# A change to a kernel

A Trainium2 kernel in Tile. Each change is traced through the code before it is run; then its result is given, and at the end why.

## The inputs

From the reference program:

~~~python
kernel_name = 'mk_adj_preln_d4_adj_64_76e23d'
~~~

The reference program's inputs, by name, type and shape:

~~~text
x: float32 [16, 1024, 64]
adj: float32 [16, 1024, 1024]
nodemask: bool [16, 1024]
L0_gnn_t: float32 []
L0_gnn_W1: float32 [128, 64]
L0_gnn_b1: float32 [64]
L0_gnn_W2: float32 [64, 64]
L0_gnn_b2: float32 [64]
L0_gnn_E1: float32 [128, 64]
L0_gnn_be1: float32 [64]
L0_gnn_E2: float32 [64, 1]
L0_gnn_be2: float32 [1]
L2_gnn_W1: float32 [64, 128]
L2_gnn_b1: float32 [128]
L2_gnn_W2: float32 [128, 64]
L2_gnn_b2: float32 [64]
L3_gnn_W_neighbors: float32 [64, 64]
L3_gnn_W_self: float32 [64, 64]
L3_gnn_bias: float32 [1, 64]
~~~

## The kernel

This version passes the check below. Parts that the changes do not touch are left out, as marked.

~~~python
from contextlib import ExitStack
import concourse.bass as bass
import concourse.tile as tile
from concourse import mybir
from concourse._compat import with_exitstack
F32 = mybir.dt.float32
F16 = mybir.dt.float16
BF = mybir.dt.bfloat16
I32 = mybir.dt.int32
U16 = mybir.dt.uint16
U8 = mybir.dt.uint8
AF = mybir.ActivationFunctionType
ALU = mybir.AluOpType
AX = mybir.AxisListType
P = 128
C = 64
NB = 8
N = 1024
G = 32
L = 32
NCG = 16
NK = 6
NP = 4
T_THRESH = 10.0
F_ID, F_SW, F_ROW, F_LIDX, F_SGN, F_S2, F_RK, F_END = 0, 128, 380, 385, 386, 387, 403, 915
B_SW, B_SW2, B_LB, B_END = 0, 252, 504, 3576
H_ID, H_OFF, H_ONE, H_G, H_PI, H_END = 0, 128, 256, 384, 516, 1028
CAPS = (33, 19, 17, 15, 14, 13, 11, 10)
LOWS = (19, 17, 15, 14, 13, 11, 10, 3)
SIDES = (
# ... lines 31 to 39 left out
FINALS = ("S",) * NB
PLACES = 16
KW = N + 2
def _needed(cap, low):
    s = set()
    for m in range(low, cap + 1):
        for k in (1, 2, 3):
            s.add(k * (m - 1) // 4)
            s.add(-(-k * (m - 1) // 4))
    return sorted(s)
NEEDS = [_needed(cap, low) for cap, low in zip(CAPS, LOWS)]
QOFF = [sum(len(x) for x in NEEDS[:i]) for i in range(NB + 1)]
QT = QOFF[NB]
ROUNDS = [-(-cap // 8) for cap in CAPS]
LOFF = [8 * sum(ROUNDS[:i]) for i in range(NB + 1)]
LT = LOFF[NB]
E_ID, E_ONE, E_CAP, E_LOW, E_CN, E_Q = 0, 128, 256, 264, 272, 280
E_END = E_Q + QT
J_ID, J_BIG, J_OFF, J_ST, J_ROW, J_ONE, J_END = 0, 128, 256, 384, 1408, 2432, 2560
# ... lines 59 to 76 left out
        for i, j, _, _ in layer:
# ... lines 78 to 81 left out
def _boxes(items):
    left, out = set(items), []
    def moved(cells, d, m):
        return [(key, tuple(a + m * b for a, b in zip(v, d))) for key, v in cells]
    def grown(cells, d):
        cover, seen, m = list(cells), set(cells), 1
        more = moved(cells, d, m)
        while all(z in left and z not in seen for z in more):
            cover += more
            seen |= set(more)
            m += 1
            more = moved(cells, d, m)
        return cover, m
# ... lines 95 to 122 left out
def _program(cap, low, sides, final):
    kept = _network(cap, low)
    want, after = {w: "F" for w in _needed(cap, low)}, []
    for layer, side in zip(kept[::-1], sides[::-1]):
        after.append(dict(want))
        for i, j, _, _ in layer:
            want[i] = "S" if side in (0, 2) else "P"
            want[j] = "S" if side in (1, 2) else "P"
    at = {w: (0, w) for w in range(cap)}
    free, out = list(range(PLACES)), []
# ... lines 133 to 159 left out
        for to, w in taken:
            to[w] = given.pop(0) if given else (2, free.pop(0) if free else later.pop(0))
        free = sorted(free + later + [s for _, s in given])
        items = []
        for i, j, to in plans:
# ... lines 165 to 170 left out
        for _, _, to in plans:
# ... lines 172 to 182 left out
    return _spaced(out), [(x, dims) for _, x, dims in _boxes([((at[w][0],), (at[w][1], q))
                                                              for q, w in enumerate(_needed(cap, low))])]
def _slots(x, dims, z):
    out = [x[1][z]]
    for n, d in dims:
        out = [s + m * d[z] for s in out for m in range(n)]
    where = x[0][len(x[0]) - len(x[1]):] if len(x[0]) >= len(x[1]) else (x[0][0], x[0][0])
    return {(where[z], s) for s in out}
def _spaced(items):
    uses = [(_slots(x, d, 0), _slots(x, d, 1) | _slots(x, d, 2)) for x, d in items]
    before = [[i for i in range(j) if uses[i][0] & (uses[j][0] | uses[j][1]) or uses[i][1] & uses[j][0]]
              for j in range(len(items))]
# ... lines 195 to 205 left out
class _Op:
    __slots__ = ("engine", "cost", "issue", "outs", "ins", "delay", "table", "uses", "slack")
    def __init__(self, engine, cost, issue, outs, ins, delay=0.0, table=None, uses=None):
        self.engine, self.cost, self.issue, self.outs, self.ins = engine, cost, issue, outs, ins
        self.delay, self.table, self.uses, self.slack = delay, table, uses, None
class _Planner:
    slack = {"DVE": 0.8, "POOL": 2.0, "SP": 0.2}
    def __init__(self, tc):
        self.free, self.used, self.done, self.table = {}, {}, set(), None
        self.streams, self.banks = [], [[None, None] for _ in range(3)]
        self.tc, self.line, self.writer, self.readers = tc, [], {}, {}
    def add(self, rank, stream):
        self.streams.append([rank, len(self.streams), stream, None, None])
    def regions(self, ap):
        size = mybir.dt.size(ap.dtype)
        dims = list(ap.ap)
        if str(ap.space).endswith(bass.MemoryType.DRAM):
            lo = ap.offset
        else:
            step = dims[0][0]
            lo = ap.offset % step if step else ap.offset
            dims = dims[1:]
        starts = [lo]
        while len(dims) > 1 and dims[0][0] > sum((n - 1) * abs(s) for s, n in dims[1:]) and dims[0][1] <= 16:
            step, n = dims.pop(0)
            starts = [x + m * step for x in starts for m in range(n)]
        wide = sum((n - 1) * abs(s) for s, n in dims) + 1
        return [(ap.tensor.name, x * size, (x + wide) * size) for x in starts]
    def start(self, op):
        t = self.free.get(op.engine, 0.0)
        for aps, writes in ((op.ins, False), (op.outs, True)):
            for name, lo, hi in aps:
                for a, b, end, wrote, engine in self.used.get(name, ()):
                    if a < hi and lo < b and (writes or wrote):
                        if engine != op.engine:
                            end += (op.slack or self.slack.get(op.engine, 0.4)) if wrote else 0.12
                        elif engine == "DVE":
                            end += 0.115
                        t = max(t, end)
        return t
    def commit(self, op, t):
        if op.table and op.table != self.table:
            t += 1.3
            self.table = op.table
        end = t + op.cost
        self.free[op.engine] = end
        end += op.delay
        for aps, wrote in ((op.ins, False), (op.outs, True)):
            for name, lo, hi in aps:
                log = self.used.setdefault(name, [])
                if wrote:
                    log[:] = [x for x in log if not (lo <= x[0] and x[1] <= hi)]
                else:
                    log[:] = [x for x in log if x[3] or not (lo <= x[0] and x[1] <= hi and x[4] == op.engine)]
                log.append((lo, hi, end, wrote, op.engine))
        made = op.issue()
        if op.engine == "DVE":
            self.chain(op, made.ins)
    def chain(self, op, made):
        def needs(other, sync):
            kind = mybir.DependencyClass.Sync if sync else mybir.DependencyClass.NoSync
            self.tc.add_manual_dep(made, other.name, mybir.DependencyInfo(kind, mybir.DependencyReason.DATA),
                                   reason="order")
# ... lines 269 to 339 left out
        _, _, i, h = best
# ... lines 341 to 343 left out
    def release(self, bank):
        i, h, n = bank
        for k in range(2) if n == 2 else (h,):
            self.banks[i][k] = max(self.free.values(), default=0.0)
    def run(self):
        while True:
            moving = True
            while moving:
                before = len(self.done), sum(s[3] is not None for s in self.streams)
                for s in self.streams:
                    self.advance(s)
                self.streams = [s for s in self.streams if s[2] is not None or s[3] is not None]
                moving = before != (len(self.done), sum(s[3] is not None for s in self.streams))
            if not self.streams:
                return
            heads = {}
            for s in self.streams:
                if s[3] is not None:
                    heads.setdefault(s[3].engine, []).append((self.start(s[3]), s))
            assert heads, [s[4] for s in self.streams]
            best = None
            for these in heads.values():
                first = min(t for t, _ in these)
                t, s = min(((t, s) for t, s in these if t <= first + 0.02), key=lambda c: (c[1][0], c[1][1]))
                if best is None or t < best[0]:
                    best = (t, s)
            t, s = best
            op, s[3] = s[3], None
            self.commit(op, t)
@with_exitstack
def general_path(ctx: ExitStack, tc: tile.TileContext, t: dict, out: bass.AP):
    nc = tc.nc
    x_in, adj, nodemask = t["x"], t["adj"], t["nodemask"]
    B = x_in.shape[0]
    const = ctx.enter_context(tc.tile_pool(name="const", bufs=1))
    loads = ctx.enter_context(tc.tile_pool(name="loads", bufs=3))
    graph = ctx.enter_context(tc.tile_pool(name="graph", bufs=1))
    nodes = ctx.enter_context(tc.tile_pool(name="nodes", bufs=2))
    srt = ctx.enter_context(tc.tile_pool(name="srt", bufs=2))
    wpool = ctx.enter_context(tc.tile_pool(name="wpool", bufs=2))
    work = ctx.enter_context(tc.tile_pool(name="work", bufs=2))
    rows = ctx.enter_context(tc.tile_pool(name="rows", bufs=1))
    psum = ctx.enter_context(tc.tile_pool(name="psum", bufs=1, space=bass.MemoryType.PSUM))
    dram = ctx.enter_context(tc.tile_pool(name="dram", bufs=2, space=bass.MemoryType.DRAM))
    def bank(dt=F32):
        return psum.tile([P, 2048 // mybir.dt.size(dt)], dt, tag="t", name="pt", bufs=2)
    def big(shape, dt):
        return work.tile(shape, dt, tag="big", name="big", bufs=4)
    def mid(shape, dt):
        return work.tile(shape, dt, tag="mid", name="mid", bufs=4)
    cf = const.tile([P, F_END], F32, name="cf")
    nc.sync.dma_start(cf, t["cf"])
    cb = const.tile([P, B_END], BF, name="cb")
    nc.scalar.dma_start(cb, t["cb"])
    ch = const.tile([P, H_END], F16, name="ch")
# ... lines 399 to 407 left out
    def swin(table, o):
        return table[:, 124 - o:252 - o]
    sw_f, sw_b, sw_b256 = cf[:, F_SW:F_SW + 252], cb[:, B_SW:B_SW + 252], cb[:, B_SW2:B_SW2 + 252]
    eps = const.tile([P, 1], F32, name="eps")
    nc.vector.memset(eps, 1e-5)
    def weight(name, n):
        w = const.tile([n, t[name].shape[1]], F32, name=name)
        nc.gpsimd.dma_start(w, t[name])
        return w
    def column(name, n):
        w = const.tile([n, 1], F32, name=name)
        nc.gpsimd.dma_start(w, t[name].rearrange("(n o) -> n o", o=1))
        return w
    def along(name, src):
        w = const.tile([P, C], F32, name=name)
        nc.gpsimd.dma_start(w, bass.AP(tensor=src.tensor, offset=src.offset, ap=[[0, P], [1, C]]))
        return w[:, None, :].to_broadcast([P, NB, C])
# ... lines 425 to 430 left out
    mask8 = const.tile([B * NB, P], U8, name="mask8")
    nc.gpsimd.dma_start(mask8, nodemask.rearrange("b (i p) -> (b i) p", p=P))
    maskf = const.tile([B * NB, P], F32, name="maskf")
# ... lines 434 to 436 left out
    mask = const.tile([P, B, NB], F32, name="mask")
    nc.vector.tensor_copy(mask.rearrange("p b i -> p (b i)"), pm[:, :B * NB])
    def preln(x):
        ha = nodes.tile([P, NB, C + 1], F32, name="ha")
        s = nodes.tile([P, 4, NB], F32, name="stat")
        xc = mid([P, NB, C], F32)
        sq = mid([P, NB, C], F32)
        nc.vector.tensor_reduce(s[:, 0], x, AX.X, ALU.add)
        nc.vector.tensor_scalar(s[:, 1], s[:, 0], 1.0 / C, None, op0=ALU.mult)
        nc.vector.tensor_tensor(xc, x, s[:, 1, :, None].to_broadcast([P, NB, C]), ALU.subtract)
        nc.scalar.activation(sq, xc, AF.Square)
        nc.vector.tensor_reduce(s[:, 2], sq, AX.X, ALU.add)
        nc.scalar.activation(s[:, 3], s[:, 2], AF.Sqrt, bias=eps, scale=1.0 / C)
        nc.vector.reciprocal(s[:, 2], s[:, 3])
        nc.vector.tensor_tensor(xc, xc, s[:, 2, :, None].to_broadcast([P, NB, C]), ALU.mult)
        nc.vector.tensor_scalar(ha[:, :, :C], xc, 0.0, None, op0=ALU.max)
        nc.gpsimd.memset(ha[:, :, C:], 1.0)
        return ha
    def transposed(h, dst):
        for q in range(2):
            p = bank()
            for u in range(4):
                nc.tensor.transpose(p[:C, u * P:(u + 1) * P], h[:, 4 * q + u, :C], identf)
            nc.scalar.copy(dst[:, q * 512:(q + 1) * 512], p[:C, :])
    def messages(h, adjt, dst, p0):
        for q in range(2):
            p = bank()
            for j in range(NB):
                nc.tensor.matmul(p[p0:p0 + C, :], h[:, j, :C], adjt[:, j, q * 512:(q + 1) * 512],
                                 start=j == 0, stop=j == NB - 1)
            nc.scalar.copy(dst[:, q * 512:(q + 1) * 512], p[p0:p0 + C, :])
    def per_node(p, lhs, w):
        for i in range(NB):
            nc.tensor.matmul(p[:, i * C:(i + 1) * C], lhs[:, i * P:(i + 1) * P], w, start=True, stop=True)
        return p.rearrange("p (i c) -> p i c", c=C)
    def load_graph(b):
        adjt = graph.tile([P, NB, N], F32, name="adjt")
        validt = graph.tile([P, NB, N], F16, name="validt")
        rems = [work.tile([P, NB // 2, N], U8, tag="cd", name="rem") for _ in range(2)]
        for i in range(NB):
            a = loads.tile([P, N], F32, name="a")
# ... lines 478 to 492 left out
            si = nodes.tile([P, 2], I32, name="si")
            nc.vector.tensor_scalar(si[:, 0:1], cum[:, N - 1:N], 1.0, None, op0=ALU.add)
            nc.vector.tensor_scalar(si[:, 1:2], si[:, 0:1], 1, None, op0=ALU.arith_shift_right)
            sf = nodes.tile([P, 4], F32, name="sf")
# ... lines 497 to 515 left out
        deg = graph.tile([P, 3, NB], F32, name="deg")
# ... lines 517 to 536 left out
    def layer1(x, adjt):
        ha = preln(x)
        den = nodes.tile([P, NB], F32, name="den")
# ... lines 540 to 559 left out
    def network(key, pay):
        def exchange(a, b, lo, hi, pa, pb, plo, phi, shape):
# ... lines 562 to 566 left out
            m = srt.tile([P, 512], F16, name="sm", bufs=1)
            d = srt.tile([P, 512], F16, name="sd", bufs=1)
# ... lines 569 to 577 left out
        def fresh():
            return (srt.tile([P, 512], F32, name="sk"),
                    None if pay is None else srt.tile([P, 512], F16, name="sp"))
        def step(size, mirror):
            nonlocal key, pay
            h = size // 2
            k2, p2 = fresh()
            def halves(v):
                if v is None:
                    return None, None
                v = v.rearrange("p (u v) -> p u v", v=size)
                return v[:, :, :h], (v[:, :, size - 1:h - 1:-1] if mirror else v[:, :, h:])
            (a, b), (lo, hi), (pa, pb), (plo, phi) = map(halves, (key, k2, pay, p2))
            exchange(a, b, lo, hi, pa, pb, plo, phi, (512 // size, h))
            key, pay = k2, p2
# ... lines 593 to 611 left out
        key, pay = k2, p2
# ... lines 613 to 617 left out
    def rank_nodes(ha):
        key = srt.tile([P, 512], F32, name="sk")
# ... lines 620 to 627 left out
        key, order = network(key, pidx)
# ... lines 629 to 634 left out
        scratch = dram.tile([G, C, L], F32, name="scratch")
# ... lines 636 to 638 left out
        split = srt.tile([P, 3, NCG, L], BF, name="split", bufs=1)
# ... lines 640 to 643 left out
        key = srt.tile([P, 512], F32, name="sk")
        nc.vector.scalar_tensor_tensor(key, order, sgn, rkc, op0=ALU.mult, op1=ALU.add)
        key, _ = network(key, None)
# ... lines 647 to 659 left out
        buk = srt.tile([P, NB, NCG, 4], F16, name="buk", bufs=1)
        bits = srt.tile([P, NP, NB, NCG, 4], F16, name="bits", bufs=1)
# ... lines 662 to 672 left out
    def positions(validt):
        kb = rows.tile([P, NK, N], F16, name="kb")
        kr = rows.tile([P, 512], F16, name="kr")
        coef = rows.tile([P, 512], F32, name="coef")
# ... lines 677 to 696 left out
    def bucket_weights(cg, buk, bits):
        bk = buk[:, :, cg, None, :]
        oh = wpool.tile([P, NB, G + 1, 4], BF, name="oh")
        nc.vector.tensor_tensor(oh, bk.to_broadcast([P, NB, G + 1, 4]),
                                iota_g[:, None].to_broadcast([P, NB, G + 1, 4]), ALU.is_equal)
        below = wpool.tile([P, NB, G, 4], BF, name="below")
        nc.vector.tensor_tensor(below, bk.to_broadcast([P, NB, G, 4]),
                                iota_g[:, None, 1:].to_broadcast([P, NB, G, 4]), ALU.is_lt)
        edge = wpool.tile([P, NB, G, 4], BF, name="edge", bufs=1)
        nc.vector.tensor_tensor(edge, oh[:, :, 1:], oh[:, :, :G], ALU.subtract)
        pieces = [wpool.tile([P, NB, G, 4], BF, name="piece", bufs=5) for _ in range(NP)]
# ... lines 708 to 711 left out
        return [w.rearrange("p j g c -> p j (g c)") for w in kinds]
    def ts(o, a, s0, op0, s1=None, op1=None):
        if op1 is None:
            nc.vector.tensor_scalar(o, a, s0, None, op0=op0)
        else:
            nc.vector.tensor_scalar(o, a, s0, s1, op0=op0, op1=op1)
    SHR, AND = ALU.logical_shift_right, ALU.bitwise_and
    def bit_counts(w):
        c1, c2, c4, u = (rows.tile([P, 512], U16, name=n) for n in ("c1", "c2", "c4", "tmp"))
        tt = nc.vector.tensor_tensor
        ts(u, w, 1, SHR, 0x5555, AND)
        tt(c1, w, u, ALU.subtract)
        ts(u, c1, 2, SHR, 0x3333, AND)
        ts(c2, c1, 0x3333, AND)
        tt(c2, c2, u, ALU.add)
        ts(u, c2, 4, SHR)
        tt(c4, c2, u, ALU.add)
        ts(c4, c4, 0x0F0F, AND)
        return c1, c2, c4, u
    def select_bit(w0, w1, r):
        tt = nc.vector.tensor_tensor
        m, s, v = (rows.tile([P, 512], U16, name=n) for n in ("m", "s", "v"))
        def descend(n, first=False):
            tt(m, r, v, ALU.is_ge)
            tt(v, v, m, ALU.mult)
            tt(r, r, v, ALU.subtract)
            if first:
                ts(s, m, float(n), ALU.mult)
            else:
                ts(v, m, float(n), ALU.mult)
                tt(s, s, v, ALU.add)
        _, _, c4, u = bit_counts(w0)
# ... lines 744 to 749 left out
        top = rows.tile([P, 512], U16, name="top")
        ts(top, m, 16.0, ALU.mult)
        nc.vector.copy_predicated(w0, m, w1)
        c1, c2, c4, _ = bit_counts(w0)
        ts(v, c4, 15, AND)
        descend(8, first=True)
# ... lines 756 to 759 left out
        place = rows.tile([P, 512], BF, name="place", bufs=2)
        tt(place, s, top, ALU.add)
        return place
    def quantiles(ha, validt, split, buk, bits, kb, kr, coef):
        res = nodes.tile([P, NB, C], F32, name="res", bufs=1)
        for cgp in range(NCG // 2):
            acc = [psum.tile([P, 512], F32, name=n) for n in ("cu", "h0", "h1")]
            below_k = []
            for tl in range(4):
# ... lines 769 to 771 left out
                cd = work.tile([P, 2 + NP, 512], F16, name="cd")
                for i, w in enumerate(weights):
                    p = psum.tile([P, 512], F32, name="pg", bufs=2)
# ... lines 775 to 782 left out
                for k in range(NK):
                    pr = work.tile([P, 1 + NP, 512], BF, name="pr")
# ... lines 785 to 792 left out
            w0, w1, r = (rows.tile([P, 512], U16, name=n) for n in ("w0", "w1", "r"))
# ... lines 794 to 797 left out
            val = psum.tile([P, 512], F32, name="val")
            for tl in range(4):
                g, h = divmod(tl, 2)
                cg = 2 * cgp + g
                if h == 0:
                    tab = work.tile([P, 3, L, 4], BF, name="tab")
# ... lines 804 to 826 left out
            pv = p[:, :64].rearrange("p (f h g c) -> p f h g c", f=4, h=2, g=2)
            def part(v, h):
                v = v[:, 4 * h:4 * h + 4, :C].rearrange("p f (c g) -> p f g c", g=NCG)
                return v[:, :, 2 * cgp:2 * cgp + 2, :]
# ... lines 831 to 862 left out
    for b in range(B):
        x = nodes.tile([P, NB, C], F32, name="x")
# ... lines 865 to 872 left out
def direct_path(ctx: ExitStack, tc: tile.TileContext, t: dict, out: bass.AP, flag):
    nc = tc.nc
    x_in, adj, nodemask = t["x"], t["adj"], t["nodemask"]
    B = x_in.shape[0]
    const = ctx.enter_context(tc.tile_pool(name="const", bufs=1))
    keep = ctx.enter_context(tc.tile_pool(name="keep", bufs=1))
    psum = ctx.enter_context(tc.tile_pool(name="psum", bufs=1, space=bass.MemoryType.PSUM))
    dram = ctx.enter_context(tc.tile_pool(name="dram", bufs=1, space=bass.MemoryType.DRAM))
    def several(n, shape, dt, name, pool=keep):
        return [pool.tile(shape, dt, name=f"{name}{i}") for i in range(n)]
    cf = const.tile([P, E_END], F32, name="ef")
    nc.sync.dma_start(cf, t["ef"])
    ch = const.tile([P, J_END], F16, name="eh")
# ... lines 886 to 891 left out
    eps = const.tile([P, 1], F32, name="eps")
    nc.vector.memset(eps, 1e-5)
    zero = const.tile([1, C], F32, name="zero")
    nc.vector.memset(zero, 0.0)
    bad = const.tile([P, NB], F32, name="bad")
    nc.vector.memset(bad, 0.0)
    wcol = const.tile([P, 3], F32, name="wcol")
    for k, w in enumerate((0.25, 0.5, 0.25)):
        nc.vector.memset(wcol[:, k:k + 1], w)
    def weight(name, n):
        w = const.tile([n, t[name].shape[1]], F32, name=name)
        nc.gpsimd.dma_start(w, t[name])
        return w
    def column(name, n):
        w = const.tile([n, 1], F32, name=name)
        nc.gpsimd.dma_start(w, t[name].rearrange("(n o) -> n o", o=1))
        return w
    def row(name, src):
        w = const.tile([1, NB * C], F32, name=name)
        nc.gpsimd.dma_start(w.rearrange("p (i c) -> p i c", c=C),
                            bass.AP(tensor=src.tensor, offset=src.offset, ap=[[0, 1], [0, NB], [1, C]]))
        return w
# ... lines 914 to 919 left out
    banks = [psum.tile([P, N], F32, name=f"pair{i}") for i in range(3)]
    places = psum.tile([P, PLACES, C], F32, name="places")
    mask8 = const.tile([B * NB, P], U8, name="mask8")
    nc.gpsimd.dma_start(mask8, nodemask.rearrange("b (i p) -> (b i) p", p=P))
    maskf = const.tile([B * NB, P], F32, name="maskf")
    nc.vector.tensor_copy(maskf, mask8)
    nc.tensor.transpose(banks[0][:, :B * NB], maskf, identf[:B * NB, :B * NB])
    mask = const.tile([P, B, NB], F32, name="mask")
    nc.vector.tensor_copy(mask.rearrange("p b i -> p (b i)"), banks[0][:, :B * NB])
    A = several(4, [P, N], F32, "a")
    AT = several(2, [P, N], F32, "at")
    adjt = keep.tile([P, NB, N], F32, name="adjt")
    nb = keep.tile([P, NB, KW], F16, name="nb")
    gone = keep.tile([P, NB, N], F16, name="gone")
    nbts = several(2, [P, NB, P], F16, "nbt")
    halves = several(3, [P, N], F16, "half")
    kts = several(2, [P, KW], F16, "kt")
    rest = keep.tile([P, N], F16, name="rest")
    founds = several(2, [P, LT], F16, "found")
    indexes = several(2, [P, LT], I32, "index")
    far = keep.tile([P, 3, QT], F32, name="far")
    wtss = several(2, [P, QT], F32, "wts")
    sizes = (CAPS[0], CAPS[1], CAPS[2], CAPS[3], CAPS[4])
    home = (0, 1, 2, 3, 4, 1, 2, 3)
    raws = [keep.tile([P, n, C], F32, name=f"raw{i}") for i, n in enumerate(sizes)]
    other = keep.tile([P, CAPS[0], C], F32, name="other")
    part = keep.tile([P, max(len(x) for x in NEEDS), C], F32, name="part")
    xs = several(3, [P, NB, C], F32, "x")
    h2s = several(3, [P, NB, C], F32, "h2")
    hs = several(2, [P, NB, C + 1], F32, "h")
    h3 = keep.tile([P, NB, C], F32, name="h3")
    for h in hs:
        nc.vector.memset(h[:, :, C:], 1.0)
    bigs = several(3, [P, N], F32, "big")
    spread = keep.tile([P, NB, P], F32, name="spread")
    fin = keep.tile([P, NB, C], F32, name="fin")
    res = keep.tile([P, NB, C], F32, name="res")
    aggs = keep.tile([P, NB, C], F32, name="aggs")
    def small(n, shape, name, dt=F32):
        return several(n, shape, dt, name)
    stats = small(3, [P, 5, NB], "stat")
# ... lines 961 to 966 left out
    hid = keep.tile([P, N], F32, name="hid")
    junk = keep.tile([P, C], F32, name="junk")
    adjt_ds = [dram.tile([NB, P, N], F32, name=f"adjt_d{k}") for k in range(4)]
    keys_ds = [dram.tile([N, KW], F16, name=f"keys_d{k}") for k in range(2)]
    agg_ds = [dram.tile([N, C], F32, name=f"agg_d{k}") for k in range(2)]
    h_ds = [dram.tile([N + 1, C], F32, name=f"h_d{k}") for k in range(3)]
    for h_d in h_ds:
        nc.gpsimd.dma_start(h_d[N:N + 1], zero)
    plan = _Planner(tc)
    done = plan.done
    def post(*names):
        done.update(names)
    def bank(got):
        i, h, n = got
        return banks[i][:, h * 512:h * 512 + n * 512]
    def n_of(o):
        return o.free_size()
    def tt(o, a, b, op, uses=None):
        return _Op("DVE", 0.068 + n_of(o) / 960, lambda: nc.vector.tensor_tensor(o, a, b, op), [o], [a, b], uses=uses)
    def ts(o, a, s0, op0, s1=None, op1=None, fast=1.0):
        more = [s for s in (s0, s1) if isinstance(s, bass.AP)]
        kw = {} if op1 is None else {"op1": op1}
        return _Op("DVE", 0.068 + n_of(o) / 960 / fast,
                   lambda: nc.vector.tensor_scalar(o, a, s0, s1, op0=op0, **kw), [o], [a, *more])
    def stt(o, a, s, b, op0, op1):
        more = [s] if isinstance(s, bass.AP) else []
        return _Op("DVE", 0.068 + n_of(o) / 960,
                   lambda: nc.vector.scalar_tensor_tensor(o, a, s, b, op0=op0, op1=op1), [o], [a, b, *more])
    def recip(o, a):
        return _Op("DVE", 0.113, lambda: nc.vector.reciprocal(o, a), [o], [a])
    def act(o, a, f, bias=None, scale=None, accum=None, table=None):
        kw = {k: v for k, v in (("bias", bias), ("scale", scale), ("accum_out", accum)) if v is not None}
        more = [s for s in (bias, scale) if isinstance(s, bass.AP)]
        outs = [o] if accum is None else [o, accum]
        cost = 0.05 + n_of(o) * 0.00104
        if more:
            cost = max(cost + 0.05, 0.35)
        return _Op("ACT", cost + (0.19 if accum is not None else 0.0),
                   lambda: nc.scalar.activation(o, a, f, **kw), outs, [a, *more], 0.0, table)
    def copy(o, a):
        return _Op("ACT", max(0.05 + n_of(o) * 0.00104, 0.21), lambda: nc.scalar.copy(o, a), [o], [a])
    def dma(o, a):
        late = 2.2 + max(o.nbytes(), a.nbytes()) / 150e3
        return _Op("SP", 0.06, lambda: nc.sync.dma_start(o, a), [o], [a], late)
    def pe(cost, issue, outs, ins):
        return _Op("PE", cost, issue, outs, ins)
    def gather(o, src, at):
        return _Op("POOL", 1.25, lambda: nc.gpsimd.indirect_dma_start(
            o, None, src, bass.IndirectOffsetOnAxis(ap=at, axis=0)), [o], [src, at], 1.8)
    def scatter(dst, at, src):
        return _Op("POOL", 1.25, lambda: nc.gpsimd.indirect_dma_start(
            dst, bass.IndirectOffsetOnAxis(ap=at, axis=0), src, None), [dst], [src, at], 2.5)
    def preln(x, h, s):
        yield _Op("DVE", 0.6, lambda: nc.vector.tensor_reduce(s[:, 0], x, AX.X, ALU.add), [s[:, 0]], [x])
        yield ts(s[:, 1], s[:, 0], -1.0 / C, ALU.mult)
        for i in range(NB):
            yield act(junk, x[:, i], AF.Square, bias=s[:, 1, i:i + 1], accum=s[:, 2, i:i + 1])
        yield act(s[:, 3], s[:, 2], AF.Sqrt, bias=eps, scale=1.0 / C, table="sqrt")
        yield recip(s[:, 2], s[:, 3])
        yield tt(s[:, 4], s[:, 1], s[:, 2], ALU.mult)
        for i in range(NB):
            yield act(h[:, i, :C], x[:, i], AF.Relu, bias=s[:, 4, i:i + 1], scale=s[:, 2, i:i + 1])
    def transposed(h, dst):
        for q in range(2):
            got = yield "bank", 1
            p = bank(got)
            def issue(q=q, p=p):
                for u in range(4):
                    nc.tensor.transpose(p[:C, u * P:(u + 1) * P], h[:, 4 * q + u, :C], identf)
            yield pe(0.9, issue, [p], [h[:, 4 * q:4 * q + 4]])
            yield copy(dst[:, q * 512:(q + 1) * 512], p[:C, :])
            plan.release(got)
    def messages(h, rows_of, p, p0, n=C, last=True):
        for j in range(NB):
            a = rows_of(j)
            if hasattr(a, "send"):
                a = yield from a
            def issue(j=j, a=a):
                for q in range(2):
                    s = slice(q * 512, (q + 1) * 512)
                    nc.tensor.matmul(p[p0:p0 + n, s], h[:, j, :n], a[:, s], start=j == 0, stop=last and j == NB - 1)
            yield pe(1.1, issue, [p], [h[:, j], a])
    def per_node(p, lhs, w, bias=None, x=None):
        def issue():
            if bias is not None:
                nc.tensor.matmul(p, onesf[0:1, :], bias, start=True, stop=False)
            if x is not None:
                nc.tensor.matmul(p, identf, x.rearrange("p i c -> p (i c)"), start=False, stop=False)
            for i in range(NB):
                nc.tensor.matmul(p[:, i * C:(i + 1) * C], lhs[:, i * P:(i + 1) * P], w, start=bias is None,
                                 stop=bias is None or i == NB - 1)
        return pe(1.3 + 0.75 * ((bias is not None) + (x is not None)), issue, [p], [lhs] + ([x] if x is not None else []))
    def nodes_of(p):
        return p.rearrange("p (i c) -> p i c", c=C)
    def load_x(b):
        if b >= 3:
            yield "wait", ("out", b - 3)
        yield dma(xs[b % 3], x_in[b].rearrange("(i p) c -> p i c", p=P))
        post(("x", b))
    def load_a(b):
        for i in range(NB):
            k = (b * NB + i - 4)
            if k >= 0:
                yield "wait", ("a free", k // NB, k % NB)
                for par in range(2):
                    yield "wait", ("turned", k // NB, k % NB // 4, par)
            yield dma(A[i % 4], adj[b, i * P:(i + 1) * P, :])
            post(("a", b, i))
    def turn(b, par):
        if b:
            yield "wait", ("adjt free", b - 1)
            yield "wait", ("spilled", b - 1)
        if b >= 2:
            yield "wait", ("deg", b - 2)
        for q in range(2):
            for i in range(4 * q, 4 * q + 4):
                yield "wait", ("a", b, i)
            for j in range(par, NB, 2):
                got = yield "bank", 1
                p = bank(got)
                def issue(p=p, j=j):
                    for u in range(4):
                        nc.tensor.transpose(p[:, u * P:(u + 1) * P], A[u][:, j * P:(j + 1) * P], identf)
# ... lines 1090 to 1141 left out
            def turned(i=i, p=p):
                for j in range(NB):
                    nc.tensor.transpose(p[:, j * P:(j + 1) * P], nb[:, i, j * P:(j + 1) * P], identh)
# ... lines 1145 to 1150 left out
            def counted(i=i, p=p, nbt=nbt):
                for q in range(2):
                    s = slice(q * 512, (q + 1) * 512)
                    nc.tensor.matmul(p[:, s], big_i, nb[:, i, s], start=True, stop=False)
                    for j in range(4 * q, 4 * q + 4):
                        nc.tensor.matmul(p[:, j * P:q * 512 + 512], nbt[:, j, :], stair[:, :q * 512 + 512 - j * P],
                                         start=False, stop=j == 4 * q + 3)
# ... lines 1158 to 1167 left out
    def keyed(b, par):
# ... lines 1169 to 1171 left out
        for i in range(par, NB, 2):
            got = yield "bank", 2
            p = bank(got)
            def issue(i=i, p=p):
                for q in range(2):
                    s = slice(q * 512, (q + 1) * 512)
                    nc.tensor.matmul(p[:, s], big_i, nb[:, i, s], start=True, stop=False)
                    nc.tensor.matmul(p[:, s], big_i, gone[:, i, s], start=False, stop=False)
                    nc.tensor.matmul(p[:, s], onerow, jrow[:, s], start=False, stop=False)
                    for j in range(4 * q, 4 * q + 4):
                        d = slice(j * P, (j + 1) * P)
                        nc.tensor.matmul(p[:, d], gone[:, j, i * P:(i + 1) * P], big_i, start=False,
                                         stop=j == 4 * q + 3 and i // 4 != q)
                    if i // 4 == q:
                        nc.tensor.matmul(p[:, i * P:(i + 1) * P], identh, big_i, start=False, stop=True)
            yield pe(3.4, issue, [p], [nb[:, i, :N], gone])
            yield act(nb[:, i, :N], p, AF.Relu)
            yield act(halves[par], p, AF.Sign, accum=ms[:, i:i + 1])
            plan.release(got)
        post(("keyed", b, par))
        if ("keyed", b, 1 - par) in done:
            post(("keyed", b))
    def ordered(b):
        yield "wait", ("keyed", b)
        ms, key, neg, over, pos = mss[b % 2], keys[b % 2], negs[b % 2], overs[b % 2], poss[b % 4]
        yield stt(key, ms, 512.0, cn8, ALU.mult, ALU.add)
        yield _Op("ACT", 0.2, lambda: nc.scalar.activation(nb[:, :, N:], ms[:, :, None].to_broadcast([P, NB, 2]),
# ... lines 1199 to 1203 left out
        p = bank(got)
        def issue():
            for q in range(2):
                nc.tensor.matmul(p[:, q * 512:(q + 1) * 512], onesf,
                                 spread[:, 4 * q:4 * q + 4].rearrange("p j m -> p (j m)"), start=True, stop=True)
# ... lines 1209 to 1221 left out
    def fetched(b):
        yield "wait", ("scattered", b)
        for k in range(NB):
            if b * NB + k >= 2:
                g = b * NB + k - 2
                yield "wait", ("list", g // NB, g % NB)
            yield dma(kts[k % 2], keys_ds[b % 2][k * P:(k + 1) * P])
            post(("fetched", b, k))
    def listed(b):
        found, index, m = founds[b % 2], indexes[b % 2], ms2[b % 2]
        if b >= 2:
            yield "wait", ("gathered", b - 2)
        for k in range(NB):
            yield "wait", ("fetched", b, k)
            kt = kts[k % 2]
            yield _Op("DVE", 0.07, lambda m=m, kt=kt, k=k: nc.vector.tensor_copy(m[:, k:k + 1], kt[:, N:N + 1]),
                      [m[:, k:k + 1]], [kt])
            src = kt[:, :N]
            for r in range(ROUNDS[k]):
                e = found[:, LOFF[k] + 8 * r:LOFF[k] + 8 * r + 8]
                yield _Op("DVE", 1.135, lambda e=e, src=src: nc.vector.max(out=e, in_=src), [e], [src])
                if r + 1 < ROUNDS[k]:
                    yield _Op("DVE", 1.2, lambda e=e, src=src: nc.vector.match_replace(
                        out=rest, in_to_replace=e, in_values=src, imm_value=0.0), [rest], [e, src])
                    src = rest
            c = slice(LOFF[k], LOFF[k + 1])
            post(("list", b, k))
            yield ts(index[:, c], found[:, c], -1.0, ALU.mult, float(N), ALU.add)
            post(("index", b, k))
        post(("listed", b))
    def weighted(b):
        yield "wait", ("listed", b)
        if b:
            yield "wait", ("weighted", b - 1)
        if b >= 2:
            yield "wait", ("sorted", b - 2)
        m, s, at, wts = ms2[b % 2], ss[b % 2], ats[b % 2], wtss[b % 2]
        yield tt(s[:, 0], m, cap8, ALU.is_gt)
        yield tt(s[:, 1], m, low8, ALU.is_lt)
        yield tt(s[:, 0], s[:, 0], s[:, 1], ALU.max)
        yield tt(bad, bad, s[:, 0], ALU.max)
        for k in range(3):
            yield ts(at[:, k], m, (k + 1) / 4, ALU.mult, -(k + 1) / 4, ALU.add)
        for k in range(NB):
            n = QOFF[k + 1] - QOFF[k]
            yield tt(far[:, :, QOFF[k]:QOFF[k + 1]],
                     cf[:, None, E_Q + QOFF[k]:E_Q + QOFF[k + 1]].to_broadcast([P, 3, n]),
                     at[:, :, k:k + 1].to_broadcast([P, 3, n]), ALU.subtract)
        yield act(far, far, AF.Abs)
        for k, w in enumerate((0.25, 0.5, 0.25)):
            yield act(far[:, k], far[:, k], AF.Relu, bias=wcol[:, k:k + 1], scale=-w)
        yield tt(wts, far[:, 0], far[:, 2], ALU.add)
        yield tt(wts, wts, far[:, 1], ALU.add)
        post(("weighted", b))
    def layer0_first(b):
        yield "wait", ("x", b)
        if b:
            yield "wait", ("layer 0", b - 1)
        x, ha = xs[b % 3], hs[0]
        yield from preln(x, ha, stats[2])
        yield from transposed(ha, bigs[0][:C])
        post(("first", b))
    def layers01(b):
# ... lines 1285 to 1314 left out
        def own(p=p):
            for i in range(NB):
                nc.tensor.matmul(p[:C + 1, i * P:(i + 1) * P], ha[:, i, :], identf, start=False, stop=i % 4 == 3)
# ... lines 1318 to 1324 left out
        def back(p=p):
            for i in range(NB):
                nc.tensor.transpose(p[:, i, :C + 1], nt[:C + 1, i * P:(i + 1) * P], identf[:C + 1, :C + 1])
# ... lines 1328 to 1331 left out
        h2 = h2s[b % 3]
# ... lines 1333 to 1337 left out
        f = "p i c -> p (i c)"
        yield stt(x.rearrange(f), mid.rearrange(f), 0.0, x.rearrange(f), ALU.max, ALU.add)
        yield stt(x.rearrange(f), mid.rearrange(f), 0.0, x.rearrange(f), ALU.min, ALU.add)
        yield from preln(x, h2, stats[0])
        yield dma(h_ds[b % 3][:N].rearrange("(i p) c -> p i c", p=P), h2)
        post(("h", b))
    programs = [_program(*z) for z in zip(CAPS, LOWS, SIDES, FINALS)]
    def gathered(b):
        yield "wait", ("h", b)
        index, h_d = indexes[b % 2], h_ds[b % 3]
        for k in range(NB):
            yield "wait", ("index", b, k)
            before = [(c, i) for c in (b - 1, b) for i in range(NB) if home[i] == home[k] and (c, i) < (b, k)]
            if before and before[-1][0] >= 0:
                yield "wait", ("block", *before[-1])
            raw = raws[home[k]]
            for s in range(CAPS[k]):
                at = LOFF[k] + s
                yield gather(raw[:, s, :], h_d, index[:, at:at + 1])
            post(("raw", b, k))
        post(("gathered", b))
    def view(v, slot, dims):
        a = v[:, slot, :]
        ap = [[s * C, n] for n, s in dims[::-1]]
        tail = [1, C]
        if ap and ap[-1][0] == C:
            tail = [1, C * ap.pop()[1]]
        return bass.AP(tensor=a.tensor, offset=a.offset, ap=[a.ap[0], *ap, tail])
    def sorted_(b):
# ... lines 1367 to 1371 left out
        wts = wtss[b % 2]
        for k in range(NB):
            yield "wait", ("raw", b, k)
            mem = (raws[home[k]], other, places)
            name = (f"raw{home[k]}", "other", "places")
            program, result = programs[k]
            for ((kind, *where), slots), dims in program:
                o, a, c = (view(mem[m], s, [(n, d[z]) for n, d in dims])
                           for z, (m, s) in enumerate(zip(where, slots)))
                x = ((kind, *where), slots)
                w, r1, r2 = ({(name[m], i) for m, i in _slots(x, dims, z)} for z in range(3))
                yield tt(o, a, c, ALU.max if kind == "max" else ALU.min, (w, r1 | r2))
            for ((m,), slots), dims in result:
                v, o = (view(z, s, [(n, d[y]) for n, d in dims])
                        for y, (z, s) in enumerate(((mem[m], slots[0]), (part, slots[1]))))
                w = wts[:, QOFF[k] + slots[1]:QOFF[k] + slots[1] + 1]
                shape = [[d[1], n] for n, d in dims[::-1]]
                v, o = (bass.AP(tensor=z.tensor, offset=z.offset,
                                ap=[z.ap[0], *[[d[y] * C, n] for n, d in dims[::-1]], [1, C]])
                        for y, z in enumerate((v, o)))
                w = bass.AP(tensor=w.tensor, offset=w.offset, ap=[w.ap[0], *shape, [0, C]])
                x = ((m,), slots)
                yield tt(o, v, w, ALU.mult, ({("part", i) for _, i in _slots(x, dims, 1)},
                                             {(name[m], i) for _, i in _slots(x, dims, 0)}))
            post(("block", b, k))
            n = len(NEEDS[k])
            yield _Op("DVE", 0.07 + n * C / 960, lambda n=n, k=k: nc.vector.tensor_reduce(
                aggs[:, k], part[:, :n].rearrange("p q c -> p c q"), AX.X, ALU.add), [aggs[:, k]], [part[:, :n]])
            yield dma(agg_ds[b % 2][k * P:(k + 1) * P], aggs[:, k])
        post(("sorted", b), ("stored", b))
    def tail(b):
        yield "wait", ("stored", b)
        if b:
            yield "wait", ("out", b - 1)
        x, h2, pos = xs[b % 3], h2s[b % 3], poss[b % 4]
        for i in range(NB):
            op = gather(res[:, i, :], agg_ds[b % 2], pos[:, i:i + 1])
# ... lines 1409 to 1415 left out
            def turned(q=q, p=p):
                for u in range(4):
                    c = slice(u * P, (u + 1) * P)
                    nc.tensor.matmul(p[:C, c], res[:, 4 * q + u, :], identf, start=True, stop=False)
                    nc.tensor.matmul(p[:C, c], h2[:, 4 * q + u, :], identf, start=False, stop=True)
# ... lines 1421 to 1441 left out
        def rows_of(j):
            a = AT[j % 2]
            yield dma(a, adjt_ds[b % 4][j])
            return a
# ... lines 1446 to 1486 left out
    one = stats[2][:, 0, 0:1]
# ... lines 1488 to 1491 left out
def kernel_body(ctx: ExitStack, tc: tile.TileContext, t: dict, out: bass.AP):
    nc = tc.nc
    pool = ctx.enter_context(tc.tile_pool(name="flag", bufs=1))
    flag = pool.tile([1, 1], I32, name="flag")
    direct_path(tc, t, out, flag)
    many = nc.values_load(flag[:1, :1], min_val=0, max_val=P)
    with tc.If(many > 0):
        general_path(tc, t, out)
def _constants():
# ... lines 1501 to 1506 left out
    ef[:, E_LOW:E_LOW + NB] = LOWS
    ef[:, E_CN:E_CN + NB] = 512 * N + N - 1 - (p[:, None] + P * np.arange(NB))
    ef[:, E_Q:E_END] = [q for need in NEEDS for q in need]
    eh = np.zeros((P, J_END), np.float32)
    eh[p, J_ID + p] = 1
    eh[p, J_BIG + p] = 2048
    eh[:, J_OFF:J_OFF + P] = 1
    eh[p, J_OFF + p] = 0
    eh[:, J_ST:J_ST + N] = p[:, None] <= np.arange(N)
    eh[0, J_ROW:J_ROW + N] = -1024 - np.arange(N)
    eh[0, J_ONE:J_ONE + P] = 1
    return {**_general_constants(), "ef": ef, "eh": eh.astype(np.float16)}
def _general_constants():
    import ml_dtypes
    import numpy as np
    p = np.arange(P)
    cf = np.zeros((P, F_END), np.float32)
    cf[p, F_ID + p] = 1
    cf[p, F_SW + 124 + p % 4] = 1
    k = p % 32 // 4
    used = k < NK
    q = np.where(used, k // 2 + 1, 0)
    w = np.where(used, np.array([0.25, 0.5, 0.25, 0])[np.minimum(k // 2, 3)], 0)
    cf[:, F_ROW] = q
    cf[:, F_ROW + 1] = np.where(used, 3 * (k % 2), 0) - q
    cf[:, F_ROW + 2] = -q
    cf[:, F_ROW + 3] = np.where(k % 2, w, -w) / 4
    cf[:, F_ROW + 4] = np.where(k % 2, 0, w)
    cf[:, F_LIDX] = p // 4
    cf[:, F_SGN] = np.where(p < C, 1024, -1024)
    col = p % 64 // 32 * 8 + p // 64 * 4 + p % 4
    cf[p[used], F_S2 + col[used]] = 1
    f = np.arange(512)
    cf[:C, F_RK:F_RK + 512] = f
    cf[C:, F_RK:F_RK + 512] = f - 1023
    cb = np.zeros((P, B_END), np.float32)
    cb[p, B_SW + 124 + p % 4] = 1
    cb[p, B_SW2 + 124 + p % 4] = 256
    for tl in range(4):
        for i in range(NK):
            for c in range(P):
                cb[32 * tl + 4 * i + c % 4, B_LB + (6 * tl + i) * P + c] = 1
    ch = np.zeros((P, H_END), np.float32)
    ch[p, H_ID + p] = 1
    ch[:, H_OFF:H_OFF + P] = 1
    ch[p, H_OFF + p] = 0
    ch[:, H_ONE:H_ONE + P] = 1
    ch[:, H_G:H_G + 132] = np.repeat(np.arange(-1, G), 4)
    ch[:C, H_PI:H_PI + 512] = f
    ch[C:, H_PI:H_PI + 512] = 512 + f
    return {"cf": cf, "cb": cb.astype(ml_dtypes.bfloat16), "ch": ch.astype(np.float16)}
_INS = ['x', 'adj', 'nodemask', 'L0_gnn_W1', 'L0_gnn_b1', 'L0_gnn_W2', 'L0_gnn_b2', 'L2_gnn_W1', 'L2_gnn_b1',
        'L2_gnn_W2', 'L2_gnn_b2', 'L3_gnn_W_neighbors', 'L3_gnn_W_self', 'L3_gnn_bias']
def kernel(**inputs):
# ... lines 1561 to 1570 left out
    for name, a in given.items():
        arrays[f"in_{name}_dram"] = a
        t[name] = nc.dram_tensor(f"in_{name}_dram", a.shape, _mybir.dt.from_np(a.dtype), kind="ExternalInput").ap()
    out = nc.dram_tensor("out_0_dram", given["x"].shape, _mybir.dt.float32, kind="ExternalOutput").ap()
# ... lines 1575 to 1579 left out
~~~

## The check

Each version is built for the chip and then run in the instruction-level simulator with its race detector on. The run must end, and the outputs must be finite and agree with the reference within bounds. A version can fail by a data race, a semaphore race, a deadlock, NaN or inf, wrong values, a read of memory that it has not written, or a refusal by the build. The simulator fills memory that was never written with NaN and refuses most reads of bytes that still belong to an earlier tile. Tile gives a tile its slot at its first write; tiles of one tag take their slots in the order in which the code first writes them, while other ready work may be reordered; a deadlock over slots is found when the kernel is built.

## Change 1, to the kernel above

~~~diff
--- before.py
+++ after.py
@@ -214,6 +214,7 @@
         self.free, self.used, self.done, self.table = {}, {}, set(), None
         self.streams, self.banks = [], [[None, None] for _ in range(3)]
         self.tc, self.line, self.writer, self.readers = tc, [], {}, {}
+        self.moved = 0.0
     def add(self, rank, stream):
         self.streams.append([rank, len(self.streams), stream, None, None])
     def regions(self, ap):
@@ -248,8 +249,13 @@
             t += 1.3
             self.table = op.table
         end = t + op.cost
-        self.free[op.engine] = end
-        end += op.delay
+        if op.engine == "SP":
+            self.moved = max(end + 1.2, self.moved) + op.delay
+            self.free["SP"] = max(end, self.moved - 5.0)
+            end = self.moved + 1.0
+        else:
+            self.free[op.engine] = end
+            end += op.delay
         for aps, wrote in ((op.ins, False), (op.outs, True)):
             for name, lo, hi in aps:
                 log = self.used.setdefault(name, [])
@@ -936,6 +942,7 @@
     kts = several(2, [P, KW], F16, "kt")
     rest = keep.tile([P, N], F16, name="rest")
     founds = several(2, [P, LT], F16, "found")
+    least = keep.tile([P, LT // 8], F32, name="least")
     indexes = several(2, [P, LT], I32, "index")
     far = keep.tile([P, 3, QT], F32, name="far")
     wtss = several(2, [P, QT], F32, "wts")
@@ -943,7 +950,6 @@
     home = (0, 1, 2, 3, 4, 1, 2, 3)
     raws = [keep.tile([P, n, C], F32, name=f"raw{i}") for i, n in enumerate(sizes)]
     other = keep.tile([P, CAPS[0], C], F32, name="other")
-    part = keep.tile([P, max(len(x) for x in NEEDS), C], F32, name="part")
     xs = several(3, [P, NB, C], F32, "x")
     h2s = several(3, [P, NB, C], F32, "h2")
     hs = several(2, [P, NB, C + 1], F32, "h")
@@ -971,7 +977,7 @@
     agg_ds = [dram.tile([N, C], F32, name=f"agg_d{k}") for k in range(2)]
     h_ds = [dram.tile([N + 1, C], F32, name=f"h_d{k}") for k in range(3)]
     for h_d in h_ds:
-        nc.gpsimd.dma_start(h_d[N:N + 1], zero)
+        nc.gpsimd.dma_start(h_d[:1], zero)
     plan = _Planner(tc)
     done = plan.done
     def post(*names):
@@ -992,6 +998,12 @@
         more = [s] if isinstance(s, bass.AP) else []
         return _Op("DVE", 0.068 + n_of(o) / 960,
                    lambda: nc.vector.scalar_tensor_tensor(o, a, s, b, op0=op0, op1=op1), [o], [a, b, *more])
+    def fma(o, v, w, a, uses):
+        def issue():
+            if a is None:
+                return nc.vector.tensor_scalar(o, v, w, None, op0=ALU.mult)
+            return nc.vector.scalar_tensor_tensor(o, v, w, a, op0=ALU.mult, op1=ALU.add)
+        return _Op("DVE", 0.068 + n_of(o) / 960, issue, [o], [v, w] if a is None else [v, w, a], uses=uses)
     def recip(o, a):
         return _Op("DVE", 0.113, lambda: nc.vector.reciprocal(o, a), [o], [a])
     def act(o, a, f, bias=None, scale=None, accum=None, table=None):
@@ -1006,8 +1018,7 @@
     def copy(o, a):
         return _Op("ACT", max(0.05 + n_of(o) * 0.00104, 0.21), lambda: nc.scalar.copy(o, a), [o], [a])
     def dma(o, a):
-        late = 2.2 + max(o.nbytes(), a.nbytes()) / 150e3
-        return _Op("SP", 0.06, lambda: nc.sync.dma_start(o, a), [o], [a], late)
+        return _Op("SP", 0.4, lambda: nc.sync.dma_start(o, a), [o], [a], max(o.nbytes(), a.nbytes()) / 380e3)
     def pe(cost, issue, outs, ins):
         return _Op("PE", cost, issue, outs, ins)
     def gather(o, src, at):
@@ -1185,7 +1196,7 @@
                     if i // 4 == q:
                         nc.tensor.matmul(p[:, i * P:(i + 1) * P], identh, big_i, start=False, stop=True)
             yield pe(3.4, issue, [p], [nb[:, i, :N], gone])
-            yield act(nb[:, i, :N], p, AF.Relu)
+            yield act(nb[:, i, :N].bitcast(U16), p, AF.Relu)
             yield act(halves[par], p, AF.Sign, accum=ms[:, i:i + 1])
             plan.release(got)
         post(("keyed", b, par))
@@ -1236,17 +1247,18 @@
             kt = kts[k % 2]
             yield _Op("DVE", 0.07, lambda m=m, kt=kt, k=k: nc.vector.tensor_copy(m[:, k:k + 1], kt[:, N:N + 1]),
                       [m[:, k:k + 1]], [kt])
-            src = kt[:, :N]
+            key = kt[:, :N].bitcast(mybir.dt.int16)
             for r in range(ROUNDS[k]):
-                e = found[:, LOFF[k] + 8 * r:LOFF[k] + 8 * r + 8]
+                z = LOFF[k] + 8 * r
+                src = (kt[:, :N] if r == 0 else rest).bitcast(U16)
+                e, f = found[:, z:z + 8].bitcast(U16), found[:, z:z + 8].bitcast(mybir.dt.int16)
                 yield _Op("DVE", 1.135, lambda e=e, src=src: nc.vector.max(out=e, in_=src), [e], [src])
+                last = least[:, z // 8 - 1:z // 8] if r else 0.0
                 if r + 1 < ROUNDS[k]:
-                    yield _Op("DVE", 1.2, lambda e=e, src=src: nc.vector.match_replace(
-                        out=rest, in_to_replace=e, in_values=src, imm_value=0.0), [rest], [e, src])
-                    src = rest
-            c = slice(LOFF[k], LOFF[k + 1])
+                    yield ts(least[:, z // 8:z // 8 + 1], f[:, 7:], last, ALU.add, 1.0, ALU.max)
+                    yield ts(rest.bitcast(mybir.dt.int16), key, least[:, z // 8:z // 8 + 1], ALU.subtract, fast=3.2)
+                yield ts(index[:, z:z + 8], f, last, ALU.add)
             post(("list", b, k))
-            yield ts(index[:, c], found[:, c], -1.0, ALU.mult, float(N), ALU.add)
             post(("index", b, k))
         post(("listed", b))
     def weighted(b):
@@ -1339,7 +1351,7 @@
         yield stt(x.rearrange(f), mid.rearrange(f), 0.0, x.rearrange(f), ALU.max, ALU.add)
         yield stt(x.rearrange(f), mid.rearrange(f), 0.0, x.rearrange(f), ALU.min, ALU.add)
         yield from preln(x, h2, stats[0])
-        yield dma(h_ds[b % 3][:N].rearrange("(i p) c -> p i c", p=P), h2)
+        yield dma(h_ds[b % 3][1:].rearrange("(i p) c -> p i c", p=P), h2)
         post(("h", b))
     programs = [_program(*z) for z in zip(CAPS, LOWS, SIDES, FINALS)]
     def gathered(b):
@@ -1381,22 +1393,23 @@
                 x = ((kind, *where), slots)
                 w, r1, r2 = ({(name[m], i) for m, i in _slots(x, dims, z)} for z in range(3))
                 yield tt(o, a, c, ALU.max if kind == "max" else ALU.min, (w, r1 | r2))
+            at = {}
             for ((m,), slots), dims in result:
-                v, o = (view(z, s, [(n, d[y]) for n, d in dims])
-                        for y, (z, s) in enumerate(((mem[m], slots[0]), (part, slots[1]))))
-                w = wts[:, QOFF[k] + slots[1]:QOFF[k] + slots[1] + 1]
-                shape = [[d[1], n] for n, d in dims[::-1]]
-                v, o = (bass.AP(tensor=z.tensor, offset=z.offset,
-                                ap=[z.ap[0], *[[d[y] * C, n] for n, d in dims[::-1]], [1, C]])
-                        for y, z in enumerate((v, o)))
-                w = bass.AP(tensor=w.tensor, offset=w.offset, ap=[w.ap[0], *shape, [0, C]])
-                x = ((m,), slots)
-                yield tt(o, v, w, ALU.mult, ({("part", i) for _, i in _slots(x, dims, 1)},
-                                             {(name[m], i) for _, i in _slots(x, dims, 0)}))
+                cells = [tuple(slots)]
+                for n, d in dims:
+                    cells = [(x + i * d[0], y + i * d[1]) for x, y in cells for i in range(n)]
+                at.update({q: (m, z) for z, q in cells})
+            last = len(NEEDS[k]) - 1
+            for q in range(last + 1):
+                m, z = at[q]
+                w = wts[:, QOFF[k] + q:QOFF[k] + q + 1]
+                n = PLACES - 1 - q % 2
+                o, to = (aggs[:, k], ("aggs", k)) if q == last - 1 else (places[:, n], ("places", n))
+                old = {("places", n)} if q > 1 else set()
+                yield fma(o, mem[m][:, z], w, places[:, n] if q > 1 else None, ({to}, {(name[m], z)} | old))
+            n = PLACES - 1 - last % 2
+            yield tt(aggs[:, k], aggs[:, k], places[:, n], ALU.add, ({("aggs", k)}, {("aggs", k), ("places", n)}))
             post(("block", b, k))
-            n = len(NEEDS[k])
-            yield _Op("DVE", 0.07 + n * C / 960, lambda n=n, k=k: nc.vector.tensor_reduce(
-                aggs[:, k], part[:, :n].rearrange("p q c -> p c q"), AX.X, ALU.add), [aggs[:, k]], [part[:, :n]])
             yield dma(agg_ds[b % 2][k * P:(k + 1) * P], aggs[:, k])
         post(("sorted", b), ("stored", b))
     def tail(b):
@@ -1513,7 +1526,7 @@
     eh[:, J_OFF:J_OFF + P] = 1
     eh[p, J_OFF + p] = 0
     eh[:, J_ST:J_ST + N] = p[:, None] <= np.arange(N)
-    eh[0, J_ROW:J_ROW + N] = -1024 - np.arange(N)
+    eh[0, J_ROW:J_ROW + N] = np.arange(N) - 2047
     eh[0, J_ONE:J_ONE + P] = 1
     return {**_general_constants(), "ef": ef, "eh": eh.astype(np.float16)}
 def _general_constants():
~~~

### Trace

1. Hunks in order.
 - `_Planner.__init__` gains `self.moved`.
 - `commit` models SP completions through `moved`.
 - `least` is a new `[P, LT // 8]` F32 tile. `part` is removed.
 - The zero row of `h_ds` moves from row N to row 0.
 - `fma` is a new op builder. `dma` gets new cost numbers.
 - `keyed` writes its Relu result into `nb` through a U16 bitcast.
 - `listed` replaces `match_replace` by subtraction of the eighth maximum, in int16.
 - h2 is stored to rows `[1:]`.
 - `sorted_` accumulates the weighted sum in `places` slots 14 and 15 and in `aggs[:, k]`.
 - `jrow` becomes `j - 2047`.

2. Planner timing. Can a different model order break a dependence? `commit` still calls `op.issue()` once per op. `free["SP"]` and `end` feed `start` and the choice of head, and `free` also feeds the choice of bank through `release`. A stream's own order stays sequential, and most cross-stream orders stay behind `yield "wait"`. Instructions come out in one serial order, each depending only on earlier ones, so new costs add no cycle. `advance` and part of `chain` are left out. All SP ops come from `dma`, so the new meaning of `delay` applies uniformly.

3. Key encoding. Before: a member had 2048 − 1024 − j = 1024 − j, and the index was 1024 − key = j. Now: a member has 2048 + j − 2047 = j + 1, from 1 to 1024. A non-member has −1024 or less, and Relu makes it 0. Is `jrow` exact in F16? Magnitudes up to 2047 are integers below 2048, so yes. The Sign accumulation gives +1 and −1 as before and never meets 0, so `ms` and the counts derived from it are unchanged.

4. U16 in `nb`. `act(nb[:, i, :N].bitcast(U16), p, AF.Relu)` is a ScalarE write to SBUF, where the PSUM 4-byte write rule does not apply. Element size stays 2, so the bytes and offsets agree. Does another matmul then read these bits as F16? In `keyed`, iteration i reads `nb[:, i, s]` only for its own i, before the Relu; other rows enter through `gone`. Columns `N:` are still written as F16, and `kt[:, N:N + 1]` is still read as F16. The scatter lines are left out; `keys_ds` and `nb` share the F16 dtype. A plain move would keep the bits, and patterns 0 to 0x400 are no NaN in F16 anyway.

5. `listed`, r = 0, k = 0: `src` is `kt` as U16, so `max` returns the eight largest j + 1. `last` is 0.0, an immediate. `least[:, 0]` becomes max(f[7] + 0, 1). `rest` becomes key − least in int16: untaken keys are negative and the taken eighth key is 0. Larger taken keys stay positive, below 1024. Read as U16, negatives become 64512 to 65535, above all taken ones and in the same order. The Trainium skill's VectorE page says integer operands are converted to fp32, exact below 2^24, so 65535 compares exactly.

6. Round r = 1: z = 8, `last = least[:, 0:1]`, f is key − least as int16, and the index is f + least = key. The next least is max(f[7] + last, 1). Middle trip r = 2 subtracts from the original `key`, not from `rest`, so no error accumulates. Last trip r = 4 for CAPS 33 writes indices 32 to 39 and skips the least and rest ops.

7. What if fewer than eight remain? f[7] + last is then 0 and the clamp gives least = 1. All taken real keys become ≥ 0, while zeros become −1 = 65535. The next round finds −1 repeatedly, and −1 + 1 = 0 is the index. With exactly eight taken, least is the smallest real key, zeros become −least, and f + least is again 0. No duplicate of a real key appears.

8. Columns of `least`: LOFF is a multiple of 8 and ROUNDS sum to 5+3+3+2+2+2+2+2 = 21, so LT // 8 = 21. Each `z // 8 - 1` read at r > 0 is the column written by round r − 1 of the same block. No unwritten column is read. For k = 1, r = 0 uses the immediate, so block boundaries do not leak.

9. The same-engine hazard: `least` is a pointer scalar of the very next VectorE op, the stale case the skill warns of. Both tiles are ordinary Tile tiles, so Tile's RAW tracking supplies the wait. `rest` written, then read by `max`, has the same cover. int16 input with an fp32 `[P, 1]` scalar is allowed for VectorE. U16 for `max` is refused by no rule in the Trainium skill; a builder restriction there remains a residual risk.

10. Row shift. Index 0 reads `h_d[:1]`, filled from `zero` for all three buffers. Index j + 1 reads row j + 1, written by `h_ds[b % 3][1:]`, which has exactly 1024 rows. Maximum index 1024 is inside N + 1 rows. The zero write and the h2 write are disjoint.

11. `fma` legality. For q = 0 and 1, `tensor_scalar` writes fp32 to `places[:, 15]` and `places[:, 14]`. For q ≥ 2, the second tensor is in `places`. The skill allows VectorE at most one tensor input from PSUM, so `mem[m]` must not be `places`. Could a result be in m = 2? `FINALS` is "S" for all blocks while internal requests use "S" or "P"; the naming points to SBUF. The `_program` lines that consume `final` are left out, and the printed lines show no PSUM result. Pointer scalar `w` is SBUF fp32.

12. Accumulation by hand, with 7 needs (cap 11, low 10): last = 6. q = 0, 2, 4, 6 use slot 15; q = 1, 3, 5 use slot 14. At q = 5 = last − 1, output goes to `aggs` from slot 14. q = 6 completes slot 15, and the final `tt` adds both. Every weight is used once. `at` expands each box with both coordinates, so q maps to its slot. All blocks have more than three needs, so `aggs` receives a real sum.

13. Lifetime. `("block", b, k)` is posted after the last read of `raw`, so gathers into the shared raw buffer still wait. Slots 14 and 15 are used after the block's program has run, by VectorE only. `uses` names ("places", n) as the program does, so the next block's writes see these reads. The `aggs` overwrite against the previous batch's DMA is a tracked WAR. Removing `part` frees more SBUF than the 84 bytes of `least` takes.

14. Weighing: no printed line produces a fault. The riskiest new access is `rest` viewed as U16 after an int16 subtraction. It closes by `ALU.max` with 1.0 and by `ts(index[:, z:z + 8], f, last, ALU.add)`. Residual doubt lies with the U16 `max` and the unseen final placement. The forecast is a pass.

Verdict before the run: it passes the check (chance of passing: 77 in 100).

### Result

The version passed the check. It also gave the right result on a Trainium2 chip.

## Why change 1 passed

A near version was refused by the build:

~~~text
AssertionError: tensor_tensor: in0 and in1 cannot both be in PSUM; an instruction reads at most one non-scalar input from PSUM (copy one to SBUF first)
  line 1492, in direct_path: plan.run()
  line 378, in run: self.commit(op, t)
  line 267, in commit: made = op.issue()
  line 989, in <lambda>: return _Op("DVE", 0.068 + n_of(o) / 960, lambda: nc.vector.tensor_tensor(o, a, b, op), [o], [a, b], uses=uses)
~~~

From that version to this one (the hunks that bear on the fault; 4 others are left out):

~~~diff
--- before.py
+++ after.py
@@ -1392,15 +1396,18 @@
             at = {}
             for ((m,), slots), dims in result:
-                for d in range(dims[0][0] if dims else 1):
-                    at[slots[1] + d * (dims[0][1][1] if dims else 0)] = (m, slots[0] + d * (dims[0][1][0] if dims else 0))
-            for q in range(len(NEEDS[k])):
+                cells = [tuple(slots)]
+                for n, d in dims:
+                    cells = [(x + i * d[0], y + i * d[1]) for x, y in cells for i in range(n)]
+                at.update({q: (m, z) for z, q in cells})
+            last = len(NEEDS[k]) - 1
+            for q in range(last + 1):
                 m, z = at[q]
                 w = wts[:, QOFF[k] + q:QOFF[k] + q + 1]
                 n = PLACES - 1 - q % 2
-                o = places[:, n]
+                o, to = (aggs[:, k], ("aggs", k)) if q == last - 1 else (places[:, n], ("places", n))
                 old = {("places", n)} if q > 1 else set()
-                yield fma(o, mem[m][:, z], w, o if q > 1 else None, ({("places", n)}, {(name[m], z)} | old))
-            yield tt(aggs[:, k], places[:, PLACES - 1], places[:, PLACES - 2], ALU.add,
-                     ({("aggs", k)}, {("places", PLACES - 1), ("places", PLACES - 2)}))
+                yield fma(o, mem[m][:, z], w, places[:, n] if q > 1 else None, ({to}, {(name[m], z)} | old))
+            n = PLACES - 1 - last % 2
+            yield tt(aggs[:, k], aggs[:, k], places[:, n], ALU.add, ({("aggs", k)}, {("aggs", k), ("places", n)}))
             post(("block", b, k))
             yield dma(agg_ds[b % 2][k * P:(k + 1) * P], aggs[:, k])
~~~

The riskiest place is the final sum of the weighted values. The near version kept both partial sums in `places`, which is a PSUM tile, and joined them with `tt(aggs[:, k], places[:, PLACES - 1], places[:, PLACES - 2], ALU.add, ...)`. The build refused it: "in0 and in1 cannot both be in PSUM". The PSUM page gives the same rule for VectorE.

Here the output of the fma at `q == last - 1` goes to `aggs[:, k]`, which is in SBUF. The closing line `tt(aggs[:, k], aggs[:, k], places[:, n], ALU.add, ...)` therefore has one PSUM input. The parity is right: slot `PLACES - 1 - last % 2` holds the other chain. Each fma with an addend reads one `places` slot, its value `mem[m][:, z]` and the scalar `w`; the right result on the chip bears out that no value it meets lies in PSUM beside the addend, since by the PSUM page a second PSUM input would read as zeros.

The key change holds because `1.0, ALU.max` keeps `least` at 1 or more, so zeros become negative, and each round subtracts from `key`. Four hunks between the versions are left out; the near version's message concerns only `tensor_tensor`, and that version was not run past the build.

The trace in hindsight. Steps 11 and 12 decided it: they cite the one-PSUM-input rule and follow both chains into `aggs`, though neither applies the rule to the closing add by name. The next round finds −1 repeatedly": a real key v becomes v − 1, at least 0, and −1 fills all eight places only if eight zeros exist, which 1024 columns with few members provide; so the words stand. Step 11 rested on left-out `_program` lines and on naming; the right result on the chip bears out that final placement. The build also settles step 9's doubt about `max` on U16, and the chip run gave the right result.

To carry over. When VectorE partial sums are kept in PSUM, check the instruction that joins them as well as each accumulation: at most one tensor input may be in PSUM.
